# A change to a kernel

A Trainium2 kernel in raw Bass. Each change is traced through the code before it is run; then its result is given, and at the end why.

## The inputs

The reference program's inputs, by name, type and shape:

~~~text
x: float32 [12500, 64]
src: int32 [400000]
dst: int32 [400000]
edge_attr_16: float32 [400000, 16]
edge_type_16: int32 [400000]
L0_gnn_weight: float32 [16, 64, 64]
L1_gnn_W_l: float32 [64, 64]
L1_gnn_b_l: float32 [64]
L1_gnn_W_r: float32 [64, 64]
L1_gnn_W_e: float32 [16, 64]
L1_gnn_b_e: float32 [64]
~~~

## The kernel

This version passes the check below. Parts that the changes do not touch are left out, as marked.

~~~python
from contextlib import ExitStack
import concourse.bass as bass
from concourse import mybir
ALU = mybir.AluOpType
ACT = mybir.ActivationFunctionType
AX = mybir.AxisListType.X
F32 = mybir.dt.float32
I32 = mybir.dt.int32
U32 = mybir.dt.uint32
BF16 = mybir.dt.bfloat16
P = 128
G = 5
NG = 5
K = G * NG
WIN = 128
TB = 7
EPS = 1e-5
WD = 2
GRAIN = 16
WU = 4
def gnn_two_layers(nc, x, src, dst, edge_attr, edge_type, w_rel, w_l, b_l, w_r, w_e, b_e, out):
    N, D = x.shape
    E = src.shape[0]
    R = w_rel.shape[0]
    A = edge_attr.shape[1]
    S = E // (P * K)
    NT = -(-N // P)
    NN = NT * P
    FULL = N // P
    PART = N - FULL * P
    WB = P // WD
    UB = WB // WU
    HW = NT * WD
    RUNS = E // GRAIN
    MAXRUN = RUNS - P // GRAIN
    LEAD = S - NT
    NB = NT // TB
    CNT = D
    M0 = D + 1 + A
    HALF = R * D // 2
    assert S * P * K == E and NB * TB == NT and NB % 2 == 0 and HALF == 512
    assert FULL == NT - 1 and S <= P and WIN == P and LEAD > 1 and UB == 4 * (NG - 1) and D == WB
    FP, FR = 125, RUNS // 125
    HC = 5
    assert FP * FR == RUNS and FR % (2 * HC) == 0
    table0 = nc.dram_tensor("rel_table", (NN * R, D), F32, kind="Internal").ap()
    table1 = nc.dram_tensor("y_table", (NN, D), F32, kind="Internal").ap()
    runs = nc.dram_tensor("edge_runs", (RUNS, 2, P), I32, kind="Internal").ap()
    counts = [nc.dram_tensor(f"counts{h}", (NT // 2 * P, NT * P), BF16, kind="Internal").ap() for h in range(2)]
    with ExitStack() as ctx:
        def sb(name, shape, dt=F32):
            return ctx.enter_context(nc.sbuf_tensor(name, shape, dt))
        def sem(name):
            return ctx.enter_context(nc.semaphore(name))
        sum0 = sb("sum0", [P, NN + WIN])
# ... lines 56 to 58 left out
        idx, rel, last = (work[:, i * S * K:(i + 1) * S * K].rearrange("p (s k) -> p s k", k=K) for i in range(3))
        idx = idx.bitcast(I32)
        y3 = work[:, :].bitcast(BF16).rearrange("p (t c) -> p t c", t=NT)
        msg = sb("msg", [P, K, M0])
        onehot = sb("onehot", [P, K, WIN])
        attr = sb("attr", [P, K, A])
        istage = sb("istage", [P, K], I32)
# ... lines 66 to 70 left out
        ident = sb("ident", [P, P])
# ... lines 72 to 79 left out
        wrel = sb("wrel", [P, R, D])
        wcomb = sb("wcomb", [P, 2, D])
        bl = sb("bl", [P, D])
        eps = sb("eps", [P, 1])
        ones = sb("ones", [P, P])
        stat = sb("stat", [P, 2, 3, TB])
        batch = sb("batch", [P, 3, 2, TB, D])
        cen, sqr, hb = (batch[:, i] for i in range(3))
        inv_cnt = sb("inv_cnt", [P, NT])
        bidx = sb("bidx", [WB, NT + 1], I32)
        bstage = sb("bstage", [WB, 1], I32)
        wbase = sb("wbase", [WB, 1])
        iota_h = sb("iota_h", [P, HW], BF16)
        hist = sb("hist", [WB, NT])
        tot = sb("tot", [NT, WB])
        bad = sb("bad", [P, 4])
        flag = sb("flag", [1, 1], I32)
        dst_i = sum0[:, 0:S * K].bitcast(I32).rearrange("p (s k) -> p s k", k=K)
        typ_i = sum0[:, S * K:2 * S * K].bitcast(I32).rearrange("p (s k) -> p s k", k=K)
# ... lines 99 to 114 left out
        keys = wrel_flat[0:WB, 2 * P:4 * P].rearrange("p (q e) -> p q e", q=2)
        etmp = wrel_flat[0:WB, 4 * P:7 * P].bitcast(I32).rearrange("p (q e) -> p q e", q=3)
        kcol = wrel_flat[:, 7 * P:8 * P].rearrange("p (q w) -> p q w", q=2)
# ... lines 118 to 120 left out
        cblk = sum1[:, 0:NT * P].bitcast(BF16).rearrange("p (b t n) -> p b t n", b=2, t=NT)
        cblk_f = sum1[:, 0:NT * P].bitcast(BF16).rearrange("p (b c) -> p b c", b=2)
        ps = ctx.enter_context(nc.psum_tensor("ps", [P, 8, 512], F32))
# ... lines 124 to 137 left out
        s_v = sem("s_v")
# ... lines 139 to 143 left out
        s_begin = sem("s_begin")
        s_ends = sem("s_ends")
        s_endsT = sem("s_endsT")
        s_bc = sem("s_bc")
        s_rows = sem("s_rows")
        s_bad = sem("s_bad")
        s_badsum = sem("s_badsum")
        s_edges = sem("s_edges")
        s_plan = sem("s_plan")
        s_end = sem("s_end")
        s_src1 = sem("s_src1")
        s_dst1 = sem("s_dst1")
        s_rel1 = sem("s_rel1")
        s_out = sem("s_out")
        s_sent = [sem(f"s_sent{h}") for h in range(2)]
        def family(prefix, names):
            return {n: sem(f"{prefix}_{n}") for n in names}
        NORM = ["sum", "cen", "sq", "var", "std", "rstd", "norm"]
        FA = family("table", NORM + ["hT", "relu", "rows", "actout", "dveout"])
        FB = family("mid", NORM + ["cols", "sumT", "x1", "cnt", "inv", "h", "hT", "back", "sign", "bias", "base",
                                   "y", "yhi", "xbase", "res1", "ymid", "ylow"])
        FC = family("fin", ["cols1", "turned", "mean", "res"])
        FK = family("keys", ["staged", "own", "made", "turned"])
        FU = family("unit", ["onehots", "done", "out"])
        FD = family("dense", ["product", "parts", "res"])
        got_runs = sem("got_runs")
        cstored = [sem(f"cstored{h}") for h in range(2)]
# ... lines 171 to 173 left out
        LY = [family(f"ly{n}", ["free", "staged", "oh", "win", "acc", "attr", "attr_used"]) for n in range(2)]
        got = [[sem(f"got{n}_{g}") for g in range(NG)] for n in range(2)]
# ... lines 176 to 180 left out
        MOST = S * -(-N // WIN)
        def edges(v):
            return v.rearrange("(s p k) -> p s k", p=P, k=K)
        def n_from(n, least):
            return not isinstance(n, int) or n >= least
        def is_dense(eng):
            return eng.value_load(flag[0:1, 0:1], min_val=0, max_val=1)
        def for_steps(eng, body, before=None, need_first=False):
            with eng.Fori(0, S) as s:
                t0 = eng.value_load(steps[0:1, bass.ds(s, 1), 0], min_val=0, max_val=MOST)
                t1 = eng.value_load(steps[0:1, bass.ds(s, 1), 1], min_val=1, max_val=MOST)
                first = None
                if need_first:
                    first = eng.value_load(steps[0:1, bass.ds(s, 1), 2], min_val=0, max_val=N - 1)
                if before:
                    before(s, t0)
                with eng.Fori(t0, t1) as t:
                    body(s, t, t0, first)
        def for_dense_steps(eng, lead, blocks):
            with eng.Fori(0, LEAD) as s:
                lead(s)
            for h in range(2):
                blocks(LEAD + h, h, h)
            with eng.Fori(1, NT // 2) as i:
                for h in range(2):
                    blocks(i * 2 + (LEAD + h), i * 2 + h, h)
        def batches(eng, body):
            for n in range(2):
                body(n, n)
            with eng.Fori(1, NB // 2 - 1) as i:
                body(i * 2, 0)
                body(i * 2 + 1, 1)
            for n in range(NB - 2, NB):
                body(n, n % 2)
        def blocks(eng, body):
            for b in range(2):
                body(b, b)
            with eng.Fori(1, NT // 2) as i:
                for h in range(2):
                    body(i * 2 + h, h)
        def counts_of(b, h):
            return counts[h][bass.ds((b - h) * (P // 2), P), :]
        def slots(v, s, g):
            return v[:, bass.ds(s, 1), g * G:g * G + G].rearrange("p s k -> p (s k)")
        def tiles(v, n):
            return v[:, bass.ds(n * TB, TB), :]
        def node_cols(v, r0, r1, n):
            return v[r0:r1, bass.ds(n * TB * P, TB * P)].rearrange("r (t p) -> r t p", p=P)
        def tile_cols(b, h, c):
            return ps[:, 4 * b + 2 * h:4 * b + 2 * h + 2, :].rearrange("p q c -> p (q c)")[:, 0:TB * P].rearrange(
                "p (t c) -> p t c", c=P)[:, :, 0:c]
        def spread(v):
            return v.unsqueeze(2).broadcast_to([P, TB, D])
        def unit_cols(u):
            q = 2 + 2 * (u % 2)
            return ps[:, q:q + 2, :].rearrange("p b (w c) -> p (b w) c", w=2)[:, :, 0:HW]
        def gather_group(pool, ly, got, table, t, g):
            pool.wait_ge(ly["staged"], t * NG + (g + 1))
            pool.nop(nofuse=True)
            for k in range(g * G, g * G + G):
                pool.indirect_dma_start(
                    msg[:, k, 0:D], None, table,
                    bass.IndirectOffsetOnAxis(ap=istage[:, k:k + 1].bitcast(U32), axis=0)).then_inc(got[g], 16)
        def product_group(pe, ly, got, rows, t, g):
            if g == 0:
                pe.wait_ge(ly["acc"], t + 1)
            pe.wait_ge(got[g], (t + 1) * (16 * G))
            pe.wait_ge(ly["oh"], t * NG + (g + 1))
            for k in range(g * G, g * G + G):
                mm = pe.matmul(ps[0:rows, 0, 0:WIN], msg[:, k, 0:rows], onehot[:, k, :],
                               start=(k == 0), stop=(k == K - 1))
            mm.then_inc(ly["free"], 1)
        def window_group(dve, ly, rows, s, t, g):
            dve.wait_ge(ly["free"], t * NG + (g + 1))
            nc.vector.tensor_copy(istage[:, g * G:g * G + G], slots(idx, s, g)).then_inc(ly["staged"], 1)
            if rows > D:
                if g == 0:
                    dve.wait_ge(ly["attr"], (t + 1) * 16)
                nc.vector.tensor_tensor(
                    msg[:, g * G:g * G + G, D + 1:M0], attr[:, g * G:g * G + G, :],
                    slots(last, s, g).unsqueeze(2).broadcast_to([P, G, A]), ALU.mult).then_inc(ly["attr_used"], 1)
            nc.vector.tensor_tensor(
                onehot[:, g * G:g * G + G, :], iota_w[:, :].unsqueeze(1).broadcast_to([P, G, WIN]),
                slots(rel, s, g).unsqueeze(2).broadcast_to([P, G, WIN]), ALU.is_equal).then_inc(ly["oh"], 1)
        def add_window(dve, ly, sums, rows, t, at):
            dve.wait_ge(ly["free"], t * NG + 2 * NG)
            dve.wait_ge(ly["acc"], t + 1)
            acc = sums[0:rows, bass.ds(at, WIN)]
            nc.vector.tensor_tensor(acc, acc, ps[0:rows, 0, 0:WIN], ALU.add).then_inc(ly["acc"], 1)
        def windows(dve, ly, sums, rows):
            def before(s, t0):
                dve.wait_ge(ly["win"], t0 + (s + 1))
                nc.vector.tensor_copy(iota_w[:, :], iota[:, :]).then_inc(ly["win"], 1)
            def step(s, t, t0, first):
                dve.wait_ge(ly["win"], t + (s + 2))
                for g in range(NG):
                    window_group(dve, ly, rows, s, t, g)
                dve.wait_ge(ly["oh"], t * NG + NG)
                nc.vector.tensor_scalar(iota_w[:, :], iota_w[:, :], float(WIN), None, ALU.add).then_inc(ly["win"], 1)
                add_window(dve, ly, sums, rows, t, nc.s_assert_within(
                    first + (t - t0) * WIN, 0, NN, skip_runtime_bounds_check_because=
                    "the windows of a superblock start at most at its last node"))
            for_steps(dve, step, before, need_first=True)
        def general_gathers(pool, ly, got, table):
            def step(s, t, t0, first):
                for g in range(NG):
                    gather_group(pool, ly, got, table, t, g)
            for_steps(pool, step)
        def general_products(pe, ly, got, rows):
            def step(s, t, t0, first):
                for g in range(NG):
                    product_group(pe, ly, got, rows, t, g)
            for_steps(pe, step)
        def normalise(dve, f, n, h):
            xin = tiles(x_sb, n)
            dve.nop(nofuse=True)
            nc.vector.tensor_reduce(stat[:, h, 0, :], xin, AX, ALU.add).then_inc(f["sum"], 1)
            dve.wait_ge(f["sum"], n + 1)
            if f is FB and n_from(n, 2):
                dve.wait_ge(ystored[h], (n - h) * 8)
            nc.vector.scalar_tensor_tensor(out=cen[:, h], in0=spread(stat[:, h, 0, :]), scalar=-1.0 / D, in1=xin,
                                           op0=ALU.mult, op1=ALU.add).then_inc(f["cen"], 1)
            dve.wait_ge(f["cen"], n + 1)
            if f is FB and n_from(n, 2):
                dve.wait_ge(f["hT"], n - 1)
            nc.vector.tensor_tensor(sqr[:, h], cen[:, h], cen[:, h], ALU.mult).then_inc(f["sq"], 1)
            dve.wait_ge(f["sq"], n + 1)
            nc.vector.tensor_reduce(stat[:, h, 1, :], sqr[:, h], AX, ALU.add).then_inc(f["var"], 1)
            dve.wait_ge(f["std"], n + 1)
            nc.vector.reciprocal(stat[:, h, 1, :], stat[:, h, 2, :]).then_inc(f["rstd"], 1)
            dve.wait_ge(f["rstd"], n + 1)
            nc.vector.tensor_tensor(hb[:, h], cen[:, h], spread(stat[:, h, 1, :]), ALU.mult).then_inc(f["norm"], 1)
        def deviation(act, f, n, h):
            act.wait_ge(f["var"], n + 1)
            nc.scalar.activation(stat[:, h, 2, :], stat[:, h, 1, :], ACT.Sqrt, bias=eps[:, 0:1],
                                 scale=1.0 / D).then_inc(f["std"], 1)
        @block.gpsimd
        def _(pool):
            nc.gpsimd.iota(iota_i[:, :], pattern=[[1, WIN]], base=0, channel_multiplier=0).then_inc(s_fill, 1)
            nc.gpsimd.iota(iota_c[:, :], pattern=[[0, 1]], base=0, channel_multiplier=1).then_inc(s_fill, 1)
            nc.gpsimd.iota(iota_h[:, :], pattern=[[1, HW]], base=0, channel_multiplier=0,
                           allow_small_or_imprecise_dtypes=True).then_inc(s_fill, 1)
            nc.gpsimd.memset(ones[:, :], 1.0).then_inc(s_fill, 1)
            nc.gpsimd.memset(eps[:, :], EPS).then_inc(s_fill, 1)
            nc.gpsimd.memset(bad[:, :], 0.0).then_inc(s_fill, 1)
            nc.gpsimd.memset(bidx[:, :], 0).then_inc(s_fill, 1)
            nc.gpsimd.memset(msg[:, :, CNT:CNT + 1], 1.0).then_inc(s_fill, 1)
            nc.gpsimd.memset(wcomb[:, :, :], 0.0).then_inc(s_wfill, 1)
            pool.wait_ge(s_edges, 1)
            nc.gpsimd.memset(sum0[:, :], 0.0).then_inc(LY[0]["acc"], 1)
            pool.wait_ge(s_plan, 1)
            for b in range(TB):
                pool.wait_ge(tstored[b], 16 * NB)
            dense = is_dense(pool)
            def gather_runs(b):
                pool.wait_ge(FK["staged"], b + 1)
                pool.nop(nofuse=True)
                pool.indirect_dma_start(
                    erows.rearrange("p q e -> p (q e)"), None, runs.rearrange("r q e -> r (q e)"),
                    bass.IndirectOffsetOnAxis(ap=bstage[:, 0:1].bitcast(U32), axis=0)).then_inc(got_runs, 16)
            with pool.If(dense > 0):
                pool.wait_ge(s_runs, 64)
                def lead(s):
                    for g in range(NG):
                        gather_group(pool, LY[0], got[0], table0, s, g)
                def with_block(s, b, h):
                    for g in range(NG):
                        gather_group(pool, LY[0], got[0], table0, s, g)
                        if g == 2:
                            gather_runs(b + 1)
                gather_runs(0)
                for_dense_steps(pool, lead, with_block)
            with pool.Else():
                general_gathers(pool, LY[0], got[0], table0)
            dense = is_dense(pool)
            with pool.If(dense > 0):
                pool.nop(nofuse=True)
            with pool.Else():
                for b in range(2):
                    pool.wait_ge(ystored[b], 8 * NB)
                pool.wait_ge(s_rel1, 1)
                general_gathers(pool, LY[1], got[1], table1)
        @block.sync
        def _(sp):
            sp.dma_start(dst_f, dst.rearrange("(p c g) -> p c g", p=FP, g=GRAIN)).then_inc(s_dstf, 16)
            sp.dma_start(x_sb[:, 0:FULL], xv).then_inc(s_x, 16)
            sp.wait_ge(s_xfill, 1)
            sp.dma_start(x_sb[0:PART, FULL], x[FULL * P:N, :]).then_inc(s_x, 16)
            sp.wait_ge(s_wfill, 1)
            sp.dma_start(wrel[0:D], w_rel.rearrange("r f o -> f r o")).then_inc(s_w, 16)
            sp.dma_start(wcomb[0:D, 1], w_l).then_inc(s_w, 16)
            sp.dma_start(wcomb[0:D, 0], w_r).then_inc(s_w, 16)
            sp.dma_start(wcomb[D:D + 1, 0], b_e.rearrange("(a d) -> a d", a=1)).then_inc(s_w, 16)
            sp.dma_start(wcomb[D + 1:M0, 0], w_e).then_inc(s_w, 16)
            sp.dma_start(bl[:, :], b_l.rearrange("(a d) -> a d", a=1).broadcast_to([P, D])).then_inc(s_w, 16)
            def store_rows(n, h):
                for t in range(TB):
                    sp.wait_ge(FA["actout"], n * TB + (t + 1))
                    sp.wait_ge(FA["dveout"], n * TB + (t + 1))
                    sp.dma_start(t0v[:, bass.ds(n * TB + t, 1), :].rearrange("p t c -> p (t c)"),
                                 tbuf[:, t].rearrange("p h c -> p (h c)")).then_inc(tstored[t], 16)
            batches(sp, store_rows)
            def load_attr(s, t, t0=None, first=None):
                sp.wait_ge(LY[0]["attr_used"], t * NG + 1)
                sp.dma_start(attr[:, :, :].rearrange("p k a -> p (k a)"),
                             attrv[bass.ds(s, 1)].rearrange("s p c -> (s p) c")).then_inc(LY[0]["attr"], 16)
            sp.wait_ge(s_plan, 1)
            dense = is_dense(sp)
            def load_counts(b, h):
                if n_from(b, 2):
                    sp.wait_ge(FD["product"], b - 1)
                sp.dma_start(cblk_f[:, h], counts_of(b, h)).then_inc(cloaded[h], 16)
# ... lines 393 to 401 left out
            def store_y(n, h):
                sp.wait_ge(FB["y"], n + 1)
                sp.dma_start(tiles(t1v, n), cen[:, h]).then_inc(ystored[h], 16)
# ... lines 405 to 410 left out
            with sp.Else():
                sp.wait_ge(FB["ylow"], NB)
                sp.wait_ge(s_end, 1)
                sp.dma_start(idx, edges(src)).then_inc(s_src1, 16)
                sp.wait_ge(FB["cols"], NB)
                sp.dma_start(dst_i, edges(dst)).then_inc(s_dst1, 16)
        @block.scalar
        def _(act):
            act.dma_start(dst_i, edges(dst)).then_inc(s_dst, 16)
            act.wait_ge(s_nfill, 1)
            act.dma_start(nxt[:, 0:S - 1], dst[K:K + (S - 1) * P * K].rearrange("(s p k) -> p s k", p=P, k=K)[:, :, 0:1]
                          .rearrange("p s k -> p (s k)"), allow_slow_non_contiguous=True).then_inc(s_nxt, 16)
            act.dma_start(nxt[0:P - 1, S - 1:S], dst[K + (S - 1) * P * K:E].rearrange("(p k) -> p k", k=K)[:, 0:1],
                          allow_slow_non_contiguous=True).then_inc(s_nxt, 16)
            act.dma_start(idx, edges(src)).then_inc(s_idx, 16)
            act.dma_start(typ_i, edges(edge_type)).then_inc(s_typ, 16)
            act.wait_ge(s_fill, 8)
            def take_rows(n, h):
                for t in range(TB):
                    act.wait_ge(FA["rows"], n * TB + (t + 1))
                    if n_from(n, 1):
                        act.wait_ge(tstored[t], n * 16)
                    nc.scalar.copy(tbuf[:, t, 0], ps[:, 4 + 2 * ((h + t) % 2), :]).then_inc(FA["actout"], 1)
            def table_batch(n, h):
                deviation(act, FA, n, h)
                if n_from(n, 1):
                    take_rows(n - 1, 1 - h)
                act.wait_ge(FA["hT"], n + 1)
                nc.scalar.activation(hTs[0:D, h], tile_cols(0, h, P)[0:D], ACT.Relu).then_inc(FA["relu"], 1)
            batches(act, table_batch)
            take_rows(NB - 1, 1)
            for q, v in enumerate((src, dst)):
                over = bass.AP(v.tensor, v.offset, [[GRAIN, MAXRUN], [1, P]])
                act.dma_start(runs[0:MAXRUN, q, :], over).then_inc(s_runs, 16)
                act.dma_start(runs[MAXRUN:MAXRUN + 1, q, :], v[E - P:E].rearrange("(r e) -> r e", r=1)).then_inc(s_runs, 16)
            act.wait_ge(s_plan, 1)
            dense = is_dense(act)
            def write_block(b, h):
                for u in range(UB):
                    if u == 0 and n_from(b, 2):
                        act.wait_ge(cstored[h], (b - h) * 8)
                    act.wait_ge(FU["done"], b * UB + (u + 1))
                    nc.scalar.copy(
                        cblk[:, h, :, u * WU * WD:(u + 1) * WU * WD].rearrange("p t (w d) -> p w t d", d=WD),
                        unit_cols(u).rearrange("p w (t d) -> p w t d", d=WD)).then_inc(FU["out"], 1)
                act.wait_ge(FU["out"], b * UB + UB)
                act.dma_start(counts_of(b, h), cblk_f[:, h]).then_inc(cstored[h], 16)
            with act.If(dense > 0):
                for b in range(TB):
                    act.wait_ge(tstored[b], 16 * NB)
                blocks(act, write_block)
            with act.Else():
                act.nop(nofuse=True)
            act.wait_ge(s_end, 1)
            def take_cols(n, h):
                if n_from(n, 2):
                    act.wait_ge(FB["base"], n - 1)
                nc.scalar.copy(cols0[0:M0, h], node_cols(sum0, 0, M0, n)).then_inc(FB["cols"], 1)
            def put_back(n, h):
                act.wait_ge(FB["hT"], n + 1)
                nc.scalar.activation(cols0[CNT:CNT + 1, h], cols0[CNT:CNT + 1, h], ACT.Sign).then_inc(FB["sign"], 1)
                nc.scalar.copy(cols0[0:D, h], tile_cols(1, h, P)[0:D]).then_inc(FB["back"], 1)
            def take_y(n, h):
                act.wait_ge(FB["base"], n + 1)
                nc.scalar.copy(cen[:, h], tile_cols(0, h, P)[:, :, D:2 * D]).then_inc(FB["y"], 1)
                nc.scalar.copy(y3[:, bass.ds(n * TB, TB), 0:D], tile_cols(0, h, P)[:, :, D:2 * D]).then_inc(FB["yhi"], 1)
            def mid_batch(n, h):
                if n_from(n, 1):
                    put_back(n - 1, 1 - h)
                deviation(act, FB, n, h)
                if not isinstance(n, int) or n < NB - 1:
                    take_cols(n + 1, 1 - h)
                if n_from(n, 1):
                    take_y(n - 1, 1 - h)
                act.wait_ge(FB["norm"], n + 1)
                nc.scalar.activation(sqr[:, h], hb[:, h], ACT.Relu).then_inc(FB["h"], 1)
# ... lines 487 to 491 left out
            with act.If(dense > 0):
# ... lines 493 to 495 left out
                act.wait_ge(FD["res"], NT)
                act.dma_start(outv[:, FULL - 1, :], x_sb[:, FULL - 1, :]).then_inc(s_sent[0], 16)
            with act.Else():
                act.wait_ge(FC["res"], NB)
# ... lines 500 to 510 left out
        def _(pe):
            def hist_step(c, q, first=False, end=False):
                pe.wait_ge(s_hoh, c + 1)
                for k in range(HC):
                    mm = pe.matmul(ps[0:WB, 7, 0:NT], hoh[:, q, k, 0:WB], hoh[:, q, k, WB:WB + NT],
                                   start=(k == 0 and first), stop=(k == HC - 1 and end))
                mm.then_inc(s_hmm, 1)
            HS = FR // HC
# ... lines 519 to 536 left out
            pe.matmul(ps[:, 4, 0:S], bc[0:S, 1, :], upper[0:S, 0:S], start=True, stop=False)
            pe.matmul(ps[:, 4, 0:S], bc[0:S, 1, :], ident[0:S, 0:S], start=False, stop=True).then_inc(s_rows, 1)
            pe.wait_ge(s_bad, 1)
            pe.matmul(ps[:, 6, 0:4], ones[:, :], bad[:, :], start=True, stop=True).then_inc(s_badsum, 1)
            pe.wait_ge(s_plan, 1)
            pe.wait_ge(s_w, 16 * 6)
            def rel_rows(n, h):
                pe.wait_ge(FA["relu"], n + 1)
                for t in range(TB):
                    if n_from(n, 1) or t >= 2:
                        pe.wait_ge(FA["actout"], n * TB + (t - 1))
                        pe.wait_ge(FA["dveout"], n * TB + (t - 1))
                    for q in range(2):
                        mm = pe.matmul(ps[:, 4 + 2 * ((h + t) % 2) + q, :], hTs[0:D, h, t, :],
                                       wrel_flat[0:D, q * HALF:(q + 1) * HALF], start=True, stop=True)
                    mm.then_inc(FA["rows"], 1)
            def table_batch(n, h):
                if n_from(n, 1):
                    rel_rows(n - 1, 1 - h)
                pe.wait_ge(FA["norm"], n + 1)
                pe.nop(nofuse=True)
                for t in range(TB):
                    mm = pe.transpose(tile_cols(0, h, P)[0:D, t, :], hb[:, h, t, :], ident[:, :])
                mm.then_inc(FA["hT"], 1)
            batches(pe, table_batch)
            rel_rows(NB - 1, 1)
            dense = is_dense(pe)
            def count_unit(b, u):
                pe.wait_ge(FU["onehots"], b * UB + (u + 1))
                if n_from(b, 1) or u >= 2:
                    pe.wait_ge(FU["out"], b * UB + (u - 1))
                for w in range(WU):
                    mm = pe.matmul(unit_cols(u)[:, w, :], oh_lo[:, u % 4, w, :], oh_hi[:, u % 4, w, :],
                                   start=True, stop=True)
                mm.then_inc(FU["done"], 1)
            with pe.If(dense > 0):
                def lead(s):
                    for g in range(NG):
                        product_group(pe, LY[0], got[0], M0, s, g)
                def with_block(s, b, h):
                    for g in range(NG):
                        if g == 0:
                            pe.wait_ge(FK["made"], b + 1)
                            pe.nop(nofuse=True)
                            pe.transpose(ps[:, 6, 0:WB], keys[:, 0, :], ident[0:WB, 0:WB])
                            pe.transpose(ps[:, 6, WB:2 * WB], keys[:, 1, :], ident[0:WB, 0:WB]).then_inc(FK["turned"], 1)
                        if g < NG - 1:
                            for u in range(4 * g, 4 * g + 4):
                                count_unit(b, u)
                        product_group(pe, LY[0], got[0], M0, s, g)
                for_dense_steps(pe, lead, with_block)
            with pe.Else():
                general_products(pe, LY[0], got[0], M0)
            def turn_h(n, h):
                pe.wait_ge(FB["h"], n + 1)
                if n_from(n, 2):
                    pe.wait_ge(FB["back"], n - 1)
                pe.nop(nofuse=True)
                for t in range(TB):
                    mm = pe.transpose(tile_cols(1, h, P)[0:D, t, :], sqr[:, h, t, :], ident[:, :])
                mm.then_inc(FB["hT"], 1)
                pe.wait_ge(FB["back"], n + 1)
                pe.wait_ge(FB["sign"], n + 1)
                for t in range(TB):
                    mm = pe.matmul(tile_cols(0, h, P)[:, t, :], cols0[0:M0, h, t, :],
                                   wcomb[0:M0].rearrange("f q d -> f (q d)"), start=True, stop=True)
                mm.then_inc(FB["base"], 1)
            def mid_batch(n, h):
                pe.wait_ge(FB["cols"], n + 1)
                if n_from(n, 2):
                    pe.wait_ge(FB["xbase"], n - 1)
                    pe.wait_ge(FB["yhi"], n - 1)
                for t in range(TB):
                    mm = pe.transpose(tile_cols(0, h, M0)[:, t, :], cols0[0:M0, h, t, :], ident[0:M0, 0:M0])
                mm.then_inc(FB["sumT"], 1)
                if n_from(n, 1):
                    turn_h(n - 1, 1 - h)
# ... lines 614 to 616 left out
            def dense_block(b, h):
                pe.wait_ge(cloaded[h], (b - h) * 8 + 16)
                if n_from(b, 2):
                    pe.wait_ge(FD["parts"], b - 1)
                for t in range(NT):
                    mm = pe.matmul(ps[:, h, 0:3 * D], cblk[:, h, t, :], y3[:, t, :], start=(t == 0), stop=(t == NT - 1))
                mm.then_inc(FD["product"], 1)
            with pe.If(dense > 0):
                pe.wait_ge(FB["ylow"], NB)
# ... lines 626 to 628 left out
                def turn_sums(n, h):
                    pe.wait_ge(FC["cols1"], n + 1)
                    pe.nop(nofuse=True)
                    for t in range(TB):
                        mm = pe.transpose(tile_cols(1, h, P)[:, t, 0:D], cols1[0:D, h, t, :], ident[0:D, 0:D])
                    mm.then_inc(FC["turned"], 1)
                batches(pe, turn_sums)
        @block.vector
        def _(dve):
            chain = [0]
            def link(ins):
                chain[0] += 1
                ins.then_inc(s_v, 1)
                dve.wait_ge(s_v, chain[0])
# ... lines 643 to 657 left out
            def hist_onehots(c, q):
                if n_from(c, 2):
                    dve.wait_ge(s_hmm, c - 1)
                for r, lo, hi in ((0, 0, WB), (1, WB, WB + NT)):
                    ins = nc.vector.tensor_tensor(
                        hoh[:, q, :, lo:hi], iota[0:FP, 0:hi - lo].unsqueeze(1).broadcast_to([FP, HC, hi - lo]),
                        fcol[:, r, bass.ds(c * HC, HC)].unsqueeze(2).broadcast_to([FP, HC, hi - lo]), ALU.is_equal)
                ins.then_inc(s_hoh, 1)
# ... lines 666 to 716 left out
            dve.sem_inc(LY[0]["free"], NG)
# ... lines 718 to 720 left out
            def take_rows(n, h):
                for t in range(TB):
                    dve.wait_ge(FA["rows"], n * TB + (t + 1))
                    if n_from(n, 1):
                        dve.wait_ge(tstored[t], n * 16)
                    nc.vector.tensor_copy(tbuf[:, t, 1], ps[:, 5 + 2 * ((h + t) % 2), :]).then_inc(FA["dveout"], 1)
            def table_batch(n, h):
                normalise(dve, FA, n, h)
                if n_from(n, 1):
                    take_rows(n - 1, 1 - h)
# ... lines 731 to 733 left out
            def stage_runs(b):
                nc.vector.tensor_copy(bstage[:, :], bidx[:, bass.ds(b, 1)]).then_inc(FK["staged"], 1)
            def make_keys(b):
                own = [0]
                def chained(ins):
                    own[0] += 1
                    ins.then_inc(FK["own"], 1)
                    dve.wait_ge(FK["own"], b * 7 + own[0])
                dve.wait_ge(got_runs, (b + 1) * 16)
                chained(nc.vector.tensor_scalar(etmp[:, 0], erows[:, 1], wbase[:, 0:1], None, ALU.subtract))
                chained(nc.vector.tensor_single_scalar(etmp[:, 1], etmp[:, 0], WD.bit_length() - 1, ALU.arith_shift_right))
                chained(nc.vector.tensor_scalar(etmp[:, 2], erows[:, 0], P.bit_length() - 1, WD.bit_length() - 1,
                                                ALU.arith_shift_right, ALU.arith_shift_left))
                chained(nc.vector.tensor_tensor(keys[:, 0], etmp[:, 0], etmp[:, 2], ALU.add))
                chained(nc.vector.tensor_single_scalar(etmp[:, 0], erows[:, 0], P - 1, ALU.bitwise_and))
                chained(nc.vector.tensor_copy(keys[:, 1], etmp[:, 0]))
                nc.vector.scalar_tensor_tensor(out=keys[:, 0], in0=etmp[:, 1], scalar=512.0, in1=keys[:, 0],
                                               op0=ALU.mult, op1=ALU.add).then_inc(FK["made"], 1)
                chained(nc.vector.tensor_scalar(wbase[:, :], wbase[:, :], float(P), None, ALU.add))
                stage_runs(b + 1)
                dve.wait_ge(FK["turned"], b + 1)
                nc.vector.tensor_copy(kcol, ps[:, 6, 0:2 * WB].rearrange("p (q w) -> p q w", q=2)).then_inc(s_v, 1)
            def unit_onehots(b, u):
                if n_from(b, 1) or u >= 4:
                    dve.wait_ge(FU["done"], b * UB + (u - 3))
                for w in range(WU):
                    c = u * WU + w
                    nc.vector.tensor_scalar(oh_lo[:, u % 4, w, :], iota_h[:, 0:P], kcol[:, 1, c:c + 1], None,
                                            ALU.is_equal)
                    ins = nc.vector.tensor_scalar(oh_hi[:, u % 4, w, :], iota_h[:, :], kcol[:, 0, c:c + 1], None,
                                                  ALU.is_equal)
                ins.then_inc(FU["onehots"], 1)
            with dve.If(dense > 0):
                base_v = chain[0]
                def add_first(s):
                    first = dve.value_load(steps[0:1, bass.ds(s, 1), 2], min_val=0, max_val=N - 1)
                    add_window(dve, LY[0], sum0, M0, s, first)
                def lead(s):
                    for g in range(NG):
                        window_group(dve, LY[0], M0, s, s, g)
                    add_first(s)
                def with_block(s, b, h):
                    for g in range(NG):
                        window_group(dve, LY[0], M0, s, s, g)
                        if g == 0:
                            make_keys(b)
                            dve.wait_ge(s_v, b + (base_v + 1))
                        if g < NG - 1:
                            for u in range(4 * g, 4 * g + 4):
                                unit_onehots(b, u)
                    add_first(s)
                stage_runs(0)
                for_dense_steps(dve, lead, with_block)
                dve.wait_ge(FU["done"], NT * UB)
                dve.wait_ge(LY[0]["acc"], S + 1)
                dve.sem_inc(s_end, 1)
            with dve.Else():
                for b in range(TB):
                    dve.wait_ge(tstored[b], 16 * NB)
                nc.vector.memset(sum1[:, :], 0.0).then_inc(LY[1]["acc"], 1)
                windows(dve, LY[0], sum0, M0)
                n_steps = dve.value_load(steps[0:1, S - 1:S, 1], min_val=1, max_val=MOST)
                dve.wait_ge(LY[0]["acc"], n_steps + 1)
                dve.sem_inc(s_end, 1)
            def split_y(n, h):
                part = y3[:, bass.ds(n * TB, TB), :]
                dve.wait_ge(FB["y"], n + 1)
                dve.wait_ge(FB["yhi"], n + 1)
                nc.vector.tensor_tensor(tiles(x_sb, n), tiles(x_sb, n), tile_cols(0, h, P)[:, :, 0:D],
                                        ALU.add).then_inc(FB["xbase"], 1)
                nc.vector.tensor_tensor(hb[:, h], cen[:, h], part[:, :, 0:D], ALU.subtract).then_inc(FB["res1"], 1)
                dve.wait_ge(FB["res1"], n + 1)
                nc.vector.tensor_copy(part[:, :, D:2 * D], hb[:, h]).then_inc(FB["ymid"], 1)
                dve.wait_ge(FB["ymid"], n + 1)
                nc.vector.tensor_tensor(part[:, :, 2 * D:3 * D], hb[:, h], part[:, :, D:2 * D],
                                        ALU.subtract).then_inc(FB["ylow"], 1)
            def mid_batch(n, h):
                dve.wait_ge(FB["sumT"], n + 1)
                sums = tile_cols(0, h, M0)
                nc.vector.tensor_tensor(tiles(x_sb, n), tiles(x_sb, n), sums[:, :, 0:D], ALU.add).then_inc(FB["x1"], 1)
                nc.vector.tensor_scalar(inv_cnt[:, bass.ds(n * TB, TB)], sums[:, :, CNT], 1.0, None,
                                        ALU.max).then_inc(FB["cnt"], 1)
# ... lines 816 to 819 left out
                nc.vector.tensor_tensor(tiles(x_sb, n), tiles(x_sb, n),
                                        bl[:, :].unsqueeze(1).broadcast_to([P, TB, D]), ALU.add).then_inc(FB["bias"], 1)
                if n_from(n, 1):
                    split_y(n - 1, 1 - h)
# ... lines 824 to 830 left out
            def dense_block(b, h):
                dve.wait_ge(FD["product"], b + 1)
                nc.vector.tensor_reduce(sqr[:, h, 0, :], ps[:, h, 0:3 * D].rearrange("p (q d) -> p d q", q=3), AX,
                                        ALU.add).then_inc(FD["parts"], 1)
                dve.wait_ge(FD["parts"], b + 1)
                xt = x_sb[:, bass.ds(b, 1), :].rearrange("p t d -> p (t d)")
                nc.vector.scalar_tensor_tensor(out=xt, in0=sqr[:, h, 0, :], scalar=inv_cnt[:, bass.ds(b, 1)], in1=xt,
                                               op0=ALU.mult, op1=ALU.add).then_inc(FD["res"], 1)
# ... lines 839 to 846 left out
                dve.sem_inc(LY[1]["free"], NG)
# ... lines 848 to 851 left out
                def results(n, h):
                    dve.wait_ge(FC["turned"], n + 1)
                    nc.vector.tensor_tensor(sqr[:, h], tile_cols(1, h, D), spread(inv_cnt[:, bass.ds(n * TB, TB)]),
                                            ALU.mult).then_inc(FC["mean"], 1)
                    dve.wait_ge(FC["mean"], n + 1)
                    nc.vector.tensor_tensor(tiles(x_sb, n), tiles(x_sb, n), sqr[:, h], ALU.add).then_inc(FC["res"], 1)
                def final_batch(n, h):
                    nc.vector.tensor_copy(cols1[0:D, h], node_cols(sum1, 0, D, n)).then_inc(FC["cols1"], 1)
                    if n_from(n, 1):
                        results(n - 1, 1 - h)
                batches(dve, final_batch)
                results(NB - 1, 1)
def kernel(**inputs):
# ... lines 865 to 871 left out
    for name in names:
        a = np.ascontiguousarray(inputs[name])
        arrays[f"in_{name}"] = a
        args.append(nc.dram_tensor(f"in_{name}", a.shape, mybir.dt.from_np(a.dtype), kind="ExternalInput").ap())
    out = nc.dram_tensor("out_x", inputs["x"].shape, F32, kind="ExternalOutput").ap()
# ... lines 877 to 880 left out
~~~

## The check

Each version is built for the chip and then run in the instruction-level simulator with its race detector on. The run must end, and the outputs must be finite and agree with the reference within bounds. A version can fail by a data race, a semaphore race, a deadlock, NaN or inf, wrong values, a read of memory that it has not written, or a refusal by the build. The simulator fills memory that was never written with NaN and refuses most reads of bytes that still belong to an earlier tile.

## Change 1, to the kernel above

~~~diff
--- before.py
+++ after.py
@@ -33,13 +33,18 @@
     HW = NT * WD
     RUNS = E // GRAIN
     MAXRUN = RUNS - P // GRAIN
-    LEAD = S - NT
+    RS, RB = NG, NG - 1
+    ROUNDS = S // RS
+    RG, RU = RS * NG, RB * UB
+    AHEAD = 3
+    KEYS_AT, TURN_AT, GATHER_AT = 9, 12, 14
+    BANKS = (0, 1, 0, 1, 7)
     NB = NT // TB
     CNT = D
     M0 = D + 1 + A
     HALF = R * D // 2
     assert S * P * K == E and NB * TB == NT and NB % 2 == 0 and HALF == 512
-    assert FULL == NT - 1 and S <= P and WIN == P and LEAD > 1 and UB == 4 * (NG - 1) and D == WB
+    assert FULL == NT - 1 and S <= P and WIN == P and ROUNDS * RS == S and ROUNDS * RB == NT + 2 and D == WB
     FP, FR = 125, RUNS // 125
     HC = 5
     assert FP * FR == RUNS and FR % (2 * HC) == 0
@@ -86,7 +91,7 @@
         batch = sb("batch", [P, 3, 2, TB, D])
         cen, sqr, hb = (batch[:, i] for i in range(3))
         inv_cnt = sb("inv_cnt", [P, NT])
-        bidx = sb("bidx", [WB, NT + 1], I32)
+        bidx = sb("bidx", [WB, NT + 2], I32)
         bstage = sb("bstage", [WB, 1], I32)
         wbase = sb("wbase", [WB, 1])
         iota_h = sb("iota_h", [P, HW], BF16)
@@ -150,6 +155,7 @@
         s_badsum = sem("s_badsum")
         s_edges = sem("s_edges")
         s_plan = sem("s_plan")
+        s_kcol = sem("s_kcol")
         s_end = sem("s_end")
         s_src1 = sem("s_src1")
         s_dst1 = sem("s_dst1")
@@ -196,14 +202,22 @@
                     before(s, t0)
                 with eng.Fori(t0, t1) as t:
                     body(s, t, t0, first)
-        def for_dense_steps(eng, lead, blocks):
-            with eng.Fori(0, LEAD) as s:
-                lead(s)
-            for h in range(2):
-                blocks(LEAD + h, h, h)
-            with eng.Fori(1, NT // 2) as i:
-                for h in range(2):
-                    blocks(i * 2 + (LEAD + h), i * 2 + h, h)
+        def rounds(body):
+            def run(eng):
+                body(0)
+                with eng.Fori(1, ROUNDS - 1) as i:
+                    body(i)
+                body(ROUNDS - 1)
+            return run
+        def units_of(c):
+            return [(v // UB, v % UB) for v in range(RU) if v * RG // RU == c]
+        def has_block(i, k):
+            return not isinstance(i, int) or i * RB + k >= 2
+        def ahead(i, c):
+            c += AHEAD
+            if isinstance(i, int) and i * RG + c >= S * NG:
+                return None
+            return i * RS + c // NG, c % NG
         def batches(eng, body):
             for n in range(2):
                 body(n, n)
@@ -241,18 +255,18 @@
                 pool.indirect_dma_start(
                     msg[:, k, 0:D], None, table,
                     bass.IndirectOffsetOnAxis(ap=istage[:, k:k + 1].bitcast(U32), axis=0)).then_inc(got[g], 16)
-        def product_group(pe, ly, got, rows, t, g):
-            if g == 0:
-                pe.wait_ge(ly["acc"], t + 1)
+        def product_group(pe, ly, got, rows, t, g, bank=0):
             pe.wait_ge(got[g], (t + 1) * (16 * G))
             pe.wait_ge(ly["oh"], t * NG + (g + 1))
             for k in range(g * G, g * G + G):
-                mm = pe.matmul(ps[0:rows, 0, 0:WIN], msg[:, k, 0:rows], onehot[:, k, :],
+                mm = pe.matmul(ps[0:rows, bank, 0:WIN], msg[:, k, 0:rows], onehot[:, k, :],
                                start=(k == 0), stop=(k == K - 1))
             mm.then_inc(ly["free"], 1)
+        def stage_group(ly, s, t, g, eng, copy):
+            eng.wait_ge(ly["free"], t * NG + (g + 1))
+            copy(istage[:, g * G:g * G + G], slots(idx, s, g)).then_inc(ly["staged"], 1)
         def window_group(dve, ly, rows, s, t, g):
             dve.wait_ge(ly["free"], t * NG + (g + 1))
-            nc.vector.tensor_copy(istage[:, g * G:g * G + G], slots(idx, s, g)).then_inc(ly["staged"], 1)
             if rows > D:
                 if g == 0:
                     dve.wait_ge(ly["attr"], (t + 1) * 16)
@@ -262,11 +276,11 @@
             nc.vector.tensor_tensor(
                 onehot[:, g * G:g * G + G, :], iota_w[:, :].unsqueeze(1).broadcast_to([P, G, WIN]),
                 slots(rel, s, g).unsqueeze(2).broadcast_to([P, G, WIN]), ALU.is_equal).then_inc(ly["oh"], 1)
-        def add_window(dve, ly, sums, rows, t, at):
+        def add_window(dve, ly, sums, rows, t, at, bank=0):
             dve.wait_ge(ly["free"], t * NG + 2 * NG)
             dve.wait_ge(ly["acc"], t + 1)
             acc = sums[0:rows, bass.ds(at, WIN)]
-            nc.vector.tensor_tensor(acc, acc, ps[0:rows, 0, 0:WIN], ALU.add).then_inc(ly["acc"], 1)
+            nc.vector.tensor_tensor(acc, acc, ps[0:rows, bank, 0:WIN], ALU.add).then_inc(ly["acc"], 1)
         def windows(dve, ly, sums, rows):
             def before(s, t0):
                 dve.wait_ge(ly["win"], t0 + (s + 1))
@@ -274,6 +288,7 @@
             def step(s, t, t0, first):
                 dve.wait_ge(ly["win"], t + (s + 2))
                 for g in range(NG):
+                    stage_group(ly, s, t, g, dve, nc.vector.tensor_copy)
                     window_group(dve, ly, rows, s, t, g)
                 dve.wait_ge(ly["oh"], t * NG + NG)
                 nc.vector.tensor_scalar(iota_w[:, :], iota_w[:, :], float(WIN), None, ALU.add).then_inc(ly["win"], 1)
@@ -288,6 +303,7 @@
             for_steps(pool, step)
         def general_products(pe, ly, got, rows):
             def step(s, t, t0, first):
+                pe.wait_ge(ly["acc"], t + 1)
                 for g in range(NG):
                     product_group(pe, ly, got, rows, t, g)
             for_steps(pe, step)
@@ -340,16 +356,14 @@
                     bass.IndirectOffsetOnAxis(ap=bstage[:, 0:1].bitcast(U32), axis=0)).then_inc(got_runs, 16)
             with pool.If(dense > 0):
                 pool.wait_ge(s_runs, 64)
-                def lead(s):
-                    for g in range(NG):
-                        gather_group(pool, LY[0], got[0], table0, s, g)
-                def with_block(s, b, h):
-                    for g in range(NG):
-                        gather_group(pool, LY[0], got[0], table0, s, g)
-                        if g == 2:
-                            gather_runs(b + 1)
+                def gather_round(i):
+                    for c in range(RG):
+                        gather_group(pool, LY[0], got[0], table0, i * RS + c // NG, c % NG)
+                        for k, u in units_of(c):
+                            if u == GATHER_AT and has_block(i, k + 1):
+                                gather_runs(i * RB + k)
                 gather_runs(0)
-                for_dense_steps(pool, lead, with_block)
+                rounds(gather_round)(pool)
             with pool.Else():
                 general_gathers(pool, LY[0], got[0], table0)
             dense = is_dense(pool)
@@ -445,20 +459,31 @@
                 act.dma_start(runs[MAXRUN:MAXRUN + 1, q, :], v[E - P:E].rearrange("(r e) -> r e", r=1)).then_inc(s_runs, 16)
             act.wait_ge(s_plan, 1)
             dense = is_dense(act)
-            def write_block(b, h):
-                for u in range(UB):
-                    if u == 0 and n_from(b, 2):
-                        act.wait_ge(cstored[h], (b - h) * 8)
-                    act.wait_ge(FU["done"], b * UB + (u + 1))
-                    nc.scalar.copy(
-                        cblk[:, h, :, u * WU * WD:(u + 1) * WU * WD].rearrange("p t (w d) -> p w t d", d=WD),
-                        unit_cols(u).rearrange("p w (t d) -> p w t d", d=WD)).then_inc(FU["out"], 1)
-                act.wait_ge(FU["out"], b * UB + UB)
-                act.dma_start(counts_of(b, h), cblk_f[:, h]).then_inc(cstored[h], 16)
+            def write_unit(b, h, u):
+                if u == 0 and n_from(b, 2):
+                    act.wait_ge(cstored[h], (b - h) * 8)
+                act.wait_ge(FU["done"], b * UB + (u + 1))
+                nc.scalar.copy(
+                    cblk[:, h, :, u * WU * WD:(u + 1) * WU * WD].rearrange("p t (w d) -> p w t d", d=WD),
+                    unit_cols(u).rearrange("p w (t d) -> p w t d", d=WD)).then_inc(FU["out"], 1)
+                if u == UB - 1:
+                    act.wait_ge(FU["out"], b * UB + UB)
+                    act.dma_start(counts_of(b, h), cblk_f[:, h]).then_inc(cstored[h], 16)
+            def write_round(i):
+                for c in range(RG):
+                    nxt_group = ahead(i, c)
+                    if nxt_group:
+                        s, g = nxt_group
+                        stage_group(LY[0], s, s, g, act, nc.scalar.copy)
+                    for k, u in units_of(c):
+                        if has_block(i, k):
+                            write_unit(i * RB + k - 2, k % 2, u)
             with act.If(dense > 0):
                 for b in range(TB):
                     act.wait_ge(tstored[b], 16 * NB)
-                blocks(act, write_block)
+                for g in range(AHEAD):
+                    stage_group(LY[0], 0, 0, g, act, nc.scalar.copy)
+                rounds(write_round)(act)
             with act.Else():
                 act.nop(nofuse=True)
             act.wait_ge(s_end, 1)
@@ -570,21 +595,22 @@
                                    start=True, stop=True)
                 mm.then_inc(FU["done"], 1)
             with pe.If(dense > 0):
-                def lead(s):
-                    for g in range(NG):
-                        product_group(pe, LY[0], got[0], M0, s, g)
-                def with_block(s, b, h):
-                    for g in range(NG):
-                        if g == 0:
-                            pe.wait_ge(FK["made"], b + 1)
-                            pe.nop(nofuse=True)
-                            pe.transpose(ps[:, 6, 0:WB], keys[:, 0, :], ident[0:WB, 0:WB])
-                            pe.transpose(ps[:, 6, WB:2 * WB], keys[:, 1, :], ident[0:WB, 0:WB]).then_inc(FK["turned"], 1)
-                        if g < NG - 1:
-                            for u in range(4 * g, 4 * g + 4):
-                                count_unit(b, u)
-                        product_group(pe, LY[0], got[0], M0, s, g)
-                for_dense_steps(pe, lead, with_block)
+                def product_round(i):
+                    for c in range(RG):
+                        for k, u in units_of(c):
+                            if u == TURN_AT and has_block(i, k + 1):
+                                pe.wait_ge(FK["made"], i * RB + k)
+                                pe.nop(nofuse=True)
+                                pe.transpose(ps[:, 6, 0:WB], keys[:, 0, :], ident[0:WB, 0:WB])
+                                pe.transpose(ps[:, 6, WB:2 * WB], keys[:, 1, :],
+                                             ident[0:WB, 0:WB]).then_inc(FK["turned"], 1)
+                            if has_block(i, k):
+                                count_unit(i * RB + k - 2, u)
+                        s = i * RS + c // NG
+                        if c % NG == 0 and n_from(s, 2):
+                            pe.wait_ge(LY[0]["acc"], s)
+                        product_group(pe, LY[0], got[0], M0, s, c % NG, BANKS[c // NG])
+                rounds(product_round)(pe)
             with pe.Else():
                 general_products(pe, LY[0], got[0], M0)
             def turn_h(n, h):
@@ -751,8 +777,12 @@
                                                op0=ALU.mult, op1=ALU.add).then_inc(FK["made"], 1)
                 chained(nc.vector.tensor_scalar(wbase[:, :], wbase[:, :], float(P), None, ALU.add))
                 stage_runs(b + 1)
+            def take_keys(b):
+                if n_from(b, 1):
+                    dve.wait_ge(FU["onehots"], b * UB)
                 dve.wait_ge(FK["turned"], b + 1)
-                nc.vector.tensor_copy(kcol, ps[:, 6, 0:2 * WB].rearrange("p (q w) -> p q w", q=2)).then_inc(s_v, 1)
+                nc.vector.tensor_copy(kcol, ps[:, 6, 0:2 * WB].rearrange("p (q w) -> p q w", q=2)).then_inc(s_kcol, 1)
+                dve.wait_ge(s_kcol, b + 1)
             def unit_onehots(b, u):
                 if n_from(b, 1) or u >= 4:
                     dve.wait_ge(FU["done"], b * UB + (u - 3))
@@ -764,26 +794,30 @@
                                                   ALU.is_equal)
                 ins.then_inc(FU["onehots"], 1)
             with dve.If(dense > 0):
-                base_v = chain[0]
-                def add_first(s):
+                def add_first(s, bank):
                     first = dve.value_load(steps[0:1, bass.ds(s, 1), 2], min_val=0, max_val=N - 1)
-                    add_window(dve, LY[0], sum0, M0, s, first)
-                def lead(s):
-                    for g in range(NG):
-                        window_group(dve, LY[0], M0, s, s, g)
-                    add_first(s)
-                def with_block(s, b, h):
-                    for g in range(NG):
-                        window_group(dve, LY[0], M0, s, s, g)
-                        if g == 0:
-                            make_keys(b)
-                            dve.wait_ge(s_v, b + (base_v + 1))
-                        if g < NG - 1:
-                            for u in range(4 * g, 4 * g + 4):
-                                unit_onehots(b, u)
-                    add_first(s)
+                    add_window(dve, LY[0], sum0, M0, s, first, bank)
+                def onehot_round(i):
+                    for c in range(RG):
+                        if c % NG == 1 and n_from(i, 1) or c > NG:
+                            if c % NG == 1:
+                                add_first(i * RS + c // NG - 1, BANKS[(c // NG - 1) % RS])
+                        nxt_group = ahead(i, c)
+                        if nxt_group:
+                            s, g = nxt_group
+                            window_group(dve, LY[0], M0, s, s, g)
+                        for k, u in units_of(c):
+                            if has_block(i, k):
+                                unit_onehots(i * RB + k - 2, u)
+                            if u == KEYS_AT and has_block(i, k + 1):
+                                make_keys(i * RB + k - 1)
+                            if u == UB - 1 and has_block(i, k + 1):
+                                take_keys(i * RB + k - 1)
                 stage_runs(0)
-                for_dense_steps(dve, lead, with_block)
+                for g in range(AHEAD):
+                    window_group(dve, LY[0], M0, 0, 0, g)
+                rounds(onehot_round)(dve)
+                add_first(S - 1, BANKS[RS - 1])
                 dve.wait_ge(FU["done"], NT * UB)
                 dve.wait_ge(LY[0]["acc"], S + 1)
                 dve.sem_inc(s_end, 1)
~~~

### Trace

1. The diff, in order.
 - Constants: `LEAD` goes; `RS`, `RB`, `ROUNDS`, `RG`, `RU`, `AHEAD`, the three `_AT` and `BANKS` arrive. `bidx` gains a column.
 - New semaphore `s_kcol`. `for_dense_steps` is replaced by `rounds`, `units_of`, `has_block`, `ahead`.
 - `product_group` gains `bank` and loses the `acc` wait; `stage_group` is split out of `window_group`; `add_window` gains `bank`. General loops regain both pieces.
 - Pool: `gather_round`. Activation: `write_unit`, `write_round`, plus staging into `istage`. PE: `product_round` on banks 0, 1, 7. Vector: `take_keys`, `onehot_round`, a final `add_first`.

2. Sizes. `HALF == 512` and D = WB = 64 give R = 16. UB = 128/2/4 = 16, RG = 25, RU = 64. FR = 1.6·S must divide by 10, so S is a multiple of 25; with 4·S/5 = NT + 2, NT a multiple of 14 and S ≤ 128, S = 125, NT = 98, ROUNDS = 25. The asserts are consistent. Unit v falls at c = 25v//64.

3. Do the blocks run from 0 to 97? `has_block` needs i·4+k ≥ 2, and the block is i·4+k−2. Round 0 has k = 2, 3, blocks 0, 1 (v = 32 at c = 12). Round 1 has 2..5; round 24 has 94..97. `h = k % 2` has the block's parity, so `(b - h) * 8` still counts 16 per earlier store of that slot.

4. What of the indices past the end? `has_block(i, k + 1)` has no upper bound. Round 24, k = 3 runs `make_keys(98)`, `take_keys(98)` and `gather_runs(99)`. `stage_runs(99)` reads column 99 of 100 in `bidx`, all zeroed by `memset(bidx[:, :], 0)`; the later fill is left out. Gathers are 0, then 1..99. `staged` reaches 100, and `gather_runs(99)` waits for 100. `make_keys(98)` wants 99·16, supplied by gathers 0..98. PE turns 99 times with `made` ≥ i·4+k = 1..99. The surplus keys end in `kcol` and feed no unit. The earlier form likewise left its last gather (98) unconsumed, and `bstage` has no write after the last one. Counts match on all sides.

5. PSUM banks for products: bank by s is 0,1,0,1,7, then 0 again. PE waits `acc >= s` for s ≥ 2. `acc` is 1 after the Pool memset and s+2 after `add_first(s)`, so `acc >= s` means `add_first(s-2)` ended.
 - s = 2, bank 0: last reader `add_first(0)`, closed. s = 3, bank 1: `add_first(1)`, closed.
 - s = 4, bank 7: last dense use s = −1; for s = 9, `add_first(4)` is well behind 7.
 - s = 5, bank 0: last used by s = 2, and `add_first(3)` is done. s = 6, bank 1: used by s = 3.
 Adjacent superblocks never share a bank, so the Vector read of s−1 and PE write of s differ in bank. Vector picks `BANKS[(c // NG - 1) % RS]`: c = 6 gives 0, c = 21 gives 1, c = 1 gives index 4, bank 7, for superblock 5i−1. The last call uses `BANKS[4]`. Both sides agree.

6. Can s = 0, 1 start too early without the `acc` wait? PE does not touch `sum0`; `add_window` itself waits `acc >= t + 1`. Banks 0 and 1 were read by the table ReLU, and `rel_rows(NB-1)` waited `relu` = NB. For banks 4 to 7, the first product waits `got`; Pool gathers only after every `tstored`, which follows `actout` and `dveout`. Closed.

7. Other banks: units use 2-3 or 4-5, turns use 6. `count_unit` waits `out` of unit u−2. Bank 6 is rewritten after `made` of the next keys, which Vector issues after `take_keys` and its `s_kcol` wait. Accumulation: only k = 0 starts a product group, and the interleaved starts clear bits only in their own banks; the Trainium skill says the zero region is one 2 KiB bank by the quadrants written.

8. `onehot`, `msg` attributes and `istage` three groups ahead: group j waits `free >= j+1`; `free` starts at 5 and is 5+j−4 = j+1 after product j−5, the last user of that slot. At c, group c+3 thus needs product c−2. The old gather from that `istage` slot was consumed by the same product through `got`. The prologue takes groups 0..2, `ahead` continues 3, 4, ..., 624 and returns None for c ≥ 22 in round 24. Each stream is one increment per group from one engine per branch.

9. Is the `istage` copy legal and exact on the Activation engine? It computes fp32, and rows are below 98·128·16 = 200704 < 2^24, so the integers survive. Both operands are SBUF with 4-byte dtypes. Its `idx` read follows `s_plan` and `free`; what orders the writes of `idx` ahead of `s_plan` is left out, so that ordering cannot be quoted.

10. Keys: removed with `make_keys` is its trailing `turned` wait. `keys` of b+1 are written after `take_keys(b)`, which waits `turned >= b+1`. `kcol` is overwritten only after `onehots >= b*UB`, all its readers. `own` counts seven chained instructions per block, and `b * 7` matches. `erows` is refilled only after `stage_runs(b+1)`, behind the chained reads. The gather's read of `bstage` is covered by the `got_runs` wait at the head of `make_keys`.

11. Deadlock? Take k = 1 in round 0.
 - Vector makes keys at v = 25 (c = 9), PE turns at v = 28 (c = 10), Vector takes at v = 31 (c = 12), Pool gathers runs at v = 30 (c = 11) after its group.
 - Vector at c = 9 has groups to 12 done and needs product 7; its run gather 0 precedes the loop. PE at c = 10 needs product 9: gather 9 was staged by Activation at c = 6.
 - PE c = 10 also wants `acc >= 2`, given by Vector at c = 6, which needs product 4.
 - `take_keys(0)` needs the turn, earlier on PE than anything waiting for c = 12's units.
 In a middle round, k = 0: keys at c = 3, turn at 4, gather at 5, take at 5; the previous run gather is at c = 24. Unit loops go 4 back (Vector on `done`) and 2 back (PE on `out`), and Activation at c needs only product c−2. PE c = 0 wants `add_first(5i-2)`, issued at c = 21; c = 5 wants `add_first(5i-1)`, issued at c = 1. Round 24 adds nothing but the surplus of step 4. No cycle appears.

12. Attribute loads are partly left out: `load_attr` wants all of superblock s−1 used, and Vector's group order is unchanged, so running ahead does not reorder it. The dense exit is `done` 98·16 and `acc` 126 = 1 + 125. General path: `general_products` carries `acc >= t + 1` and `windows` calls `stage_group`, so its behaviour is restored.

13. Weighing: no printed line yields a fault. The riskiest new access is PE writing bank `BANKS[s % 5]` while Vector still adds the last window held in that bank; `pe.wait_ge(LY[0]["acc"], s)` closes it. Remaining doubt is the unseen `idx` write and builder limits on the unrolled rounds. The forecast is a pass.

Verdict before the run: it passes the check (chance of passing: 77 in 100).

### Result

The version passed the check.

## Why change 1 passed

A near version failed with a data race:

~~~text
RaceCondition: Single-core race (core 0)
WRITE(wrel) without proper synchronization with prior op READ(wrel) which is DVE instruction #464, but this WRITE is only synchronized with DVE instructions through #461.
Prior Instruction I-7183 : DVE TensorScalarPtr wait:S[unit_done]>=9 out=[dt.bfloat16@batch_set:[[5376, 128], [1, 128]]] in=[dt.bfloat16@iota_h_set:[[196, 128], [1, 128]], dt.float32@wrel_set+1008:[[1024, 128], [1, 1]]] op0=AluOpType.is_equal reverse0=False op1=AluOpType.bypass reverse1=False apply_transpose=False is_tensor_scalar_addr=False is_scalar_tensor_tensor=False is_tensor_tensor_scan=False negate_second_output=False 
[cut]
~~~

From that version to this one:

~~~diff
--- before.py
+++ after.py
@@ -779,4 +779,6 @@
                 stage_runs(b + 1)
             def take_keys(b):
+                if n_from(b, 1):
+                    dve.wait_ge(FU["onehots"], b * UB)
                 dve.wait_ge(FK["turned"], b + 1)
                 nc.vector.tensor_copy(kcol, ps[:, 6, 0:2 * WB].rearrange("p (q w) -> p q w", q=2)).then_inc(s_kcol, 1)
~~~

The riskiest spot is `kcol`, which Vector's `unit_onehots` reads as pointer scalars and `take_keys` overwrites. Before the change, PE turned keys at `g == 0` of the next block, after `count_unit` had waited on every unit of the previous block. The copy's wait on `turned` therefore covered all the readers.

The change puts the turn at `TURN_AT` 12, before `count_unit` of unit 12. `turned` now implies only units 0 to 11 of that block. Vector's own latest `done` wait, `u - 3` at u = 15, gives 12 units as well. Units 12 to 15 stay uncovered.

The passing version closes this with `dve.wait_ge(FU["onehots"], b * UB)`: for b = 1 it waits for 16.

The near version lacks that wait. Its message shows a read with `unit_done>=9`, which is b = 0, u = 12, at `wrel_set+1008`. `kcol` starts at 896 and its second half at 960, so this is column 48, the first of unit 12. The message as printed names no write instruction, but the `kcol` copy in `take_keys(1)` is the next printed write of that column, and it is the one that the added wait guards.

The deciding rule follows from the message and the repair together: the checker wants a wait or an explicit drain even between two Vector instructions, when the later one overwrites what the earlier one read. Whether the near version goes wrong on a chip: not run.

The trace in hindsight. The forecast was right. Step 10 decided it: "`kcol` is overwritten only after `onehots >= b*UB`, all its readers", and block b−1's units end at count 16b.

Step 5 is false in "last dense use s = −1": bank 7 has no earlier dense superblock, s = 4 being its first. Its conclusion stands. Step 11 is false in "Activation at c needs only product c−2": that holds for its staging, but `write_unit` also waits on `FU["done"]` of the units at c and on `cstored`; PE counts those units before product c, so no cycle follows. Step 13 names the PE bank write as riskiest; the near run shows that the `kcol` wait of step 10 was also decisive.

Step 9 on the `idx` write and step 12 on `load_attr` rested on left-out lines. The pass settles both for the checker, along with step 13's doubt about builder limits.

To carry over. When a software-pipelining change moves a handshake earlier within a block, recount which reads of a reused buffer that handshake still covers, and check that a separate wait covers the rest, even on the same engine.
